# A change to a kernel

A Trainium2 kernel in Tile. Each change is traced through the code before it is run; then its result is given, and at the end why.

## The inputs

From the reference program:

~~~python
kernel_name = 'mk_gnn_preln_d1_gnn_r8_3a1a56'
_drawn_inputs = setup_inputs
def setup_inputs(seed: int=0):
    np.random.seed(seed)
    _w = jnp.asarray
    def _rec_inputs():
        import jax
        import jax.numpy as jnp
        _gk = jax.random.key(seed)
        x = -0.0009044 + 1 * jax.random.normal(jax.random.fold_in(_gk, 1), (12500, 32), jnp.float32)
        src = jax.random.randint(jax.random.fold_in(_gk, 2), (400000,), 0, 12500, jnp.int32)
        dst = jax.random.randint(jax.random.fold_in(_gk, 3), (400000,), 0, 12500, jnp.int32)
        _o = jnp.argsort(dst, stable=True)
        src = src[_o]
        dst = dst[_o]
        edge_attr_32 = 0.000196303 + 1.00016 * jax.random.normal(jax.random.fold_in(_gk, 11), (400000, 32), jnp.float32)
        return (x, src, dst, edge_attr_32)
    x, src, dst, edge_attr_32 = _rec_inputs()
    def _L0_gnn_setup():
        import jax, jax.numpy as jnp
        import numpy as np
        N_NODES = 6250
        N_EDGES = 100000
        X_DIM = 32
        E_DIM = 32
        HID = 64
        OUT = 32
        key = jax.random.key(seed)
        ks = jax.random.split(key, 6)
        x = jax.random.normal(ks[0], (N_NODES, X_DIM), dtype=jnp.float32)
        edge_index = jax.random.randint(ks[1], (2, N_EDGES), 0, N_NODES, dtype=jnp.int64)
        edge_attr = jax.random.normal(ks[2], (N_EDGES, E_DIM), dtype=jnp.float32)
        in_dim = 2 * X_DIM + E_DIM
        W1 = jax.random.normal(ks[3], (in_dim, HID), dtype=jnp.float32) * (1.0 / np.sqrt(in_dim))
        b1 = jnp.zeros((HID,), dtype=jnp.float32)
        W2 = jax.random.normal(ks[4], (HID, OUT), dtype=jnp.float32) * (1.0 / np.sqrt(HID))
        b2 = jnp.zeros((OUT,), dtype=jnp.float32)
        return {'x': x, 'edge_index': edge_index, 'edge_attr': edge_attr, 'W1': W1, 'b1': b1, 'W2': W2, 'b2': b2}
    _L0_gnn_all = _L0_gnn_setup()
    _L0_gnn_in = {k: v for k, v in _L0_gnn_all.items() if k in ('W1', 'b1', 'W2', 'b2')}
    del _L0_gnn_all
    return {'x': x, 'src': src, 'dst': dst, 'edge_attr_32': edge_attr_32, 'L0_gnn_W1': _L0_gnn_in['W1'], 'L0_gnn_b1': _L0_gnn_in['b1'], 'L0_gnn_W2': _L0_gnn_in['W2'], 'L0_gnn_b2': _L0_gnn_in['b2']}
def setup_inputs(seed=0):
    import zlib
    import numpy as np
    out = dict(_drawn_inputs(seed))
    spreads = {'L0_gnn_b1': (0.0, 0.1), 'L0_gnn_b2': (0.0, 0.1)}
    factors = {}
    for name, (base, spread) in spreads.items():
        noise = np.random.default_rng([zlib.crc32(name.encode()), seed]).standard_normal(out[name].shape)
        drawn = base * np.exp(spread * noise) if base else spread * noise
        out[name] = jnp.asarray(drawn.astype(out[name].dtype))
    for name, factor in factors.items():
        out[name] = (out[name] * factor).astype(out[name].dtype)
    return out
~~~

## The kernel

This version passes the check below. Parts that the changes do not touch are left out, as marked.

~~~python
from contextlib import ExitStack
import concourse.bass as bass
import concourse.tile as tile
from concourse import mybir
from concourse.masks import make_identity
from concourse._compat import with_exitstack
F32 = mybir.dt.float32
F32R = mybir.dt.float32r
F16 = mybir.dt.float16
BF16 = mybir.dt.bfloat16
I32 = mybir.dt.int32
AF = mybir.ActivationFunctionType
# ... lines 13 to 15 left out
PSUM = bass.MemoryType.PSUM
# ... lines 17 to 21 left out
P = 128
N = 12500
E = 400000
D = 32
HID = 64
NT = 98
NP = P * NT
NS = 4
W = 32
ROWS = 24
SHIFT = 8
C = 512
J = C // P
K = C // D
HALF = K // 2
NCH = 196
# ... lines 38 to 42 left out
LOAD = 4
A1 = 7
A0 = NT // A1
MM = 4
MMC = range(2, NCH - 2)
# ... lines 48 to 50 left out
SOME = 3
AHEAD = 4
BLOCK = 14
NB = NCH // BLOCK
FIRST = 16
LATE = NCH - 8
PIECE = 2 * A0
GP = 3
HELD = {0: (3, 'b1'), 2: (3, 'b2'), 4: (3, 'b3'), 6: (3, 'n0'), 8: (2, 'ht'), 10: (2, 'tr'), 12: (2, 'ea'), 14: (2, 'of'), 16: (2, 'lv'), 18: (2, 'a2'), 20: (2, 'a3'), 22: (2, 'b0')}
SOON = {(3, 0): 'a0', (3, 6): 'a2', (4, 0): 'a3', (4, 6): 'b0', (5, 0): 'b1', (5, 6): 'b2'}
ROUND = 12582912.0
LOW = 1e30
BY_ACT = range(A1 - 3, A1)
ZERO = 392
WEIGHTS = 6 * HID + D + P + 1
EPS = 1e-5
def ap(t, offset, dims):
    return bass.AP(tensor=t.tensor, offset=t.offset + offset, ap=dims)
@with_exitstack
def gnn_kernel(ctx, tc, x, src, src_mm, src_t, dst, dst_ext, lo, lo_c, ends_b, edge_attr, weights, w1, w2, b2, out):
    nc = tc.nc
    const = ctx.enter_context(tc.tile_pool(name="const", bufs=1))
    dram = ctx.enter_context(tc.tile_pool(name="dram", bufs=1, space=DRAM))
    gathered = ctx.enter_context(tc.tile_pool(name="gathered", bufs=14))
    h_d = dram.tile([NP, D], F32, name="h_d")
    q_d = dram.tile([NP, HID], F32, name="q_d")
    pen_d = dram.tile([EP], BF16, name="pen_d")
    top_d = dram.tile([NP, D], F32, name="top_d")
# ... lines 79 to 81 left out
    src_i = const.tile([P, NCH, K], I32, name="src_i")
    nc.sync.dma_start(src_i[:, :MMC.start].rearrange("p c t -> p (c t)"), src[:, :MMC.start * K])
    xs = const.tile([P, NT, D], F32, name="xs")
    x_rows = x
# ... lines 86 to 116 left out
    w1a = wt[:, 4 * HID:5 * HID]
    w1c = wt[:, 5 * HID:6 * HID]
    w2x = wt[:, 6 * HID:6 * HID + D]
    b2r = wt[:, 6 * HID + D:6 * HID + D + P]
    b1c = wt[:, 6 * HID + D + P:WEIGHTS]
# ... lines 122 to 124 left out
    lane = const.tile([P, 1], F32, name="lane")
    nc.gpsimd.iota(lane, pattern=[[0, 1]], base=0, channel_multiplier=1, allow_small_or_imprecise_dtypes=True)
    sound = const.tile([P, 1], F32, name="sound")
# ... lines 128 to 131 left out
    general_i = const.tile([1, 1], I32, name="general_i")
    late_lo = const.tile([P, NCH - 1 - LATE], F32, name="late_lo")
    def gather(c):
        n = min(K - MM * (c in MMC), (SE - c * C) // D) - (c in MMX)
        parts = []
        for k in range(0, n, SOME):
            parts.append(gathered.tile([P, SOME, D], F32, name="gh"))
            for i in range(min(SOME, n - k)):
                ins = nc.gpsimd.indirect_dma_start(
                    out=parts[-1][:, i, :], out_offset=None, in_=h_d[:, :],
                    in_offset=bass.IndirectOffsetOnAxis(ap=src_i[:, c, k + i:k + i + 1], axis=0))
                hold(c, k + i, ins)
        return parts
    early = ctx.enter_context(tc.tile_pool(name="early", bufs=2))
    raws = []
    def raw_gather(i):
        raws.append(early.tile([P, HALF, D], F32, name="xg", bufs=3))
        for k in range(HALF):
            nc.gpsimd.indirect_dma_start(
                out=raws[i][:, k, :], out_offset=None, in_=x[:, :],
                in_offset=bass.IndirectOffsetOnAxis(ap=src_i[:, i // 2, i % 2 * HALF + k:i % 2 * HALF + k + 1],
                                                    axis=0))
    for i in range(3):
        raw_gather(i)
    early_ps = ctx.enter_context(tc.tile_pool(name="early_ps", bufs=1, space=PSUM))
# ... lines 157 to 168 left out
    def hold(c, i, ins):
        at = HELD.get(i + c % 2 * (K - MM))
        if at and c // 2 - at[0] >= 0:
            waiting.append((ins, (c // 2 - at[0], at[1])))
        if (c, i) in SOON:
            waiting.append((ins, (0, SOON[c, i])))
    waiting = []
    hts = {}
    loaded_b, ats = {}, {}
    def group(out, of, last=None):
        nc.vector.tensor_scalar(out, of, 1.0 / A0, 0.5 / A0 - 0.5, op0=ALU.mult, op1=ALU.add)
        nc.vector.tensor_scalar(out, out, ROUND, None, op0=ALU.add)
        nc.vector.tensor_scalar(out if last is None else last, out, ROUND, None, op0=ALU.subtract)
# ... lines 182 to 192 left out
    def load_key_x(c):
        if c in MMX:
            two = early.tile([P, ZERO], F32R, name="zero", bufs=1)
# ... lines 196 to 199 left out
    def one_hot_x(c):
        if c in MMX:
            key, mask, spaces = extras[c]
            for k in range(0, A1, 2):
                if k:
                    spaces.append(early.tile([P, HALF, D], F32R, name="xg", bufs=3).rearrange("p k d -> p (k d)"))
# ... lines 206 to 221 left out
            hots[c] = early.tile([P, A1, MM * P], F32R, name="hot", bufs=2)
# ... lines 223 to 243 left out
    def tile(c, m):
        if c not in MMC or m == MM and c not in MMX:
            return
        if m == 0:
            mm_rows[c] = early.tile([P, MM, D], F32, name="gm", bufs=6)
        if m < MM:
            hot = [hots[c][:, k, m * P:(m + 1) * P] for k in range(A1)]
            mask, row = masks[c][:, m], mm_rows[c][:, m]
        else:
            _, mask, spaces = extras.pop(c)
            hot = [spaces[k // 2][:, k % 2 * P:(k % 2 + 1) * P] for k in range(A1)]
            row = gh[c][-1][:, SOME - 1]
        po = early_ps.tile([P, C], F32, name="pv", bufs=3)[:, :D * A0]
        for k in range(A1):
            for part in range(2):
                ins = nc.tensor.matmul(po, hot[k], hs[:, part, k].rearrange("p f a -> p (f a)"),
                                 start=(k == 0 and part == 0), stop=(k == A1 - 1 and part == 1))
        if m == 0 and c % 2 == 0:
            passes(c // 2 - 2, "n0", ins)
        passes(c // 2 - 1, "ab"[c % 2] + str(m), ins)
        of_group = po.rearrange("p (f a) -> p f a", a=A0)
        one = early.tile([P, D, A0], F32, name="one", bufs=2)
        nc.vector.tensor_tensor(one, of_group, mask[:, None, :].to_broadcast([P, D, A0]), op=ALU.mult)
        nc.vector.tensor_reduce(row, one, axis=AX.X, op=ALU.max)
    turned = set()
    def to_features(c, part):
        if c >= NCH or (c, part) in turned:
            return
        turned.add((c, part))
        if c not in hts:
            hts[c] = early.tile([P, K, D], F32, name="ht", bufs=4)
        ht = hts[c]
        n = min(K - MM * (c in MMC), (SE - c * C) // D)
        if part < J:
            r = slice(part * SOME, min((part + 1) * SOME, n))
            if r.start < n:
                nc.vector.transpose(ht[:, r].rearrange("p k e -> p (k e)"),
                                    gh[c][part][:, :r.stop - r.start].rearrange("p k f -> p (k f)"))
        elif c in MMC:
            nc.vector.transpose(ht[:, n:].rearrange("p k e -> p (k e)"),
                                mm_rows.pop(c).rearrange("p k f -> p (k f)"))
        else:
            for k in range(J, len(gh[c])):
                r = slice(k * SOME, min((k + 1) * SOME, n))
                nc.vector.transpose(ht[:, r].rearrange("p k e -> p (k e)"),
                                    gh[c][k][:, :r.stop - r.start].rearrange("p k f -> p (k f)"))
            if n < K:
                nc.vector.memset(ht[:, n:], 0.0)
# ... lines 292 to 297 left out
    def make_block(b):
        di, dn, lo_b, hi_b = loaded_b.pop(b)
        at = ats[b] = early.tile([P, NS * BLOCK, J], F32, name="at")
# ... lines 301 to 306 left out
        nc.vector.scalar_tensor_tensor(at, at, 1.0, step, op0=ALU.add, op1=ALU.mult)
        nc.vector.tensor_tensor(wide, hi_b, lo_b, op=ALU.subtract)
        nc.vector.tensor_reduce(bad[:, b, 1:2], wide, axis=AX.X, op=ALU.max)
    with tc.tile_pool(name="nodes", bufs=1) as pool, tc.tile_pool(name="nodes_ps", bufs=2, space=PSUM) as ps:
# ... lines 311 to 319 left out
        shares = [(pool.tile([P, 2, PIECE], F32, name=f"st{k}"), r) for k, r in enumerate(pieces)]
        def total(out, of):
            nc.vector.tensor_reduce(out, of, axis=AX.X, op=ALU.add)
        def norm_1(st, sq, h, of):
            n = of.shape[1]
            total(st[:, 0, :n], of)
            nc.vector.scalar_tensor_tensor(h, st[:, 0, :n, None].to_broadcast([P, n, D]), -1.0 / D, of,
                                           op0=ALU.mult, op1=ALU.add)
            nc.scalar.activation(sq, h, AF.Square)
        def norm_2(st, sq):
            n = sq.shape[1]
            total(st[:, 1, :n], sq)
            nc.scalar.activation(st[:, 0, :n], st[:, 1, :n], AF.Sqrt, scale=1.0 / D, bias=eps)
        def norm_3(st, h):
            n = h.shape[1]
            nc.vector.reciprocal(st[:, 1, :n], st[:, 0, :n])
            nc.vector.scalar_tensor_tensor(h, h, 0.0, st[:, 1, :n, None].to_broadcast([P, n, D]),
                                           op0=ALU.max, op1=ALU.mult)
        raw_st, raw_sq = {}, {}
        def raw_1(i):
            raw_st[i] = early.tile([P, 2, HALF], F32, name="xt", bufs=2)
            if i // 2 not in hts:
                hts[i // 2] = early.tile([P, K, D], F32, name="ht", bufs=4)
            raw_sq[i] = hts[i // 2][:, i % 2 * HALF:(i % 2 + 1) * HALF]
# ... lines 344 to 350 left out
        for k in (0, 1, GP, 2):
            st, r = shares[k]
            norm_1(st, sq[:, r], h[:, r], xs[:, r])
        for st, r in shares:
            norm_2(st, sq[:, r])
        for st, r in shares:
# ... lines 357 to 360 left out
        steps = [[(k, min(4, NT - k)) for k in range(t, min(t + 16, NT), 4)] for t in range(0, NT, 16)]
        hts_q = []
        def q_transpose(i):
            fours = steps[i]
            rows = fours[0][1] * D
            hp = ps.tile([P, 4, P], F32, name="hp")
            for j, (k, n) in enumerate(fours):
                nc.tensor.transpose(hp[:n * D, j], h[:, k:k + n].rearrange("p t f -> p (t f)"), ident)
            hts_q.append(pool.tile([P, 4, P], F32, name="hq", bufs=2))
            nc.vector.tensor_copy(hts_q[i][:rows, :len(fours)], hp[:rows, :len(fours)])
        def q_multiply(i):
            fours = steps[i]
            qs = pool.tile([P, 16, HID], F32, name="qs", bufs=4)
            for j in range(0, len(fours), 2):
                two = fours[j:j + 2]
                pp = ps.tile([P, 8, HID], F32, name="pp", bufs=2)
                for m, (k, n) in enumerate(two):
                    nc.tensor.matmul(pp[:, 4 * m:4 * m + n].rearrange("p t o -> p (t o)"), hts_q[i][:n * D, j + m],
                                     wq[:n * D, :n * HID], start=True, stop=True)
                k, n = two[0][0] - fours[0][0], sum(n for _, n in two)
                nc.scalar.activation(qs[:, k:k + n], pp[:, :n], AF.Copy)
            k, n = fours[0][0], sum(n for _, n in fours)
            nc.sync.dma_start(q_v[:, k:k + n], qs[:, :n])
        def parts_of(k):
            r = pieces[k]
            g = slice(r.start // A0, r.stop // A0)
            return [h[:, r].rearrange("p (g a) f -> p g a f", a=A0)] + \
                [hs[:, part, g].rearrange("p g f a -> p g a f") for part in range(2)]
        def split_1(k):
            hr, h1, _ = parts_of(k)
            nc.scalar.activation(h1, hr, AF.Copy)
        def split_2(k):
            hr, h1, h2 = parts_of(k)
            nc.vector.tensor_tensor(h2, hr, h1, op=ALU.subtract)
# ... lines 395 to 399 left out
        group(key, sp, key16)
        nc.sync.dma_start(key_d.rearrange("(p e) -> p e", p=P), key16)
        load_keys(MMC.start, nc.sync)
        de = pool.tile([P, EP // P + 1], I32, name="de")
# ... lines 404 to 423 left out
        nc.vector.tensor_tensor(late_lo, start[:, 0:1].to_broadcast([P, NCH - 1 - LATE]), lo_w[:, LATE:NCH - 1],
                                op=ALU.subtract)
        nc.vector.tensor_tensor(below, start[:, None, :].to_broadcast([P, NCH // 2, 2]), lo_w.rearrange("p (c x) -> p c x", x=2)[:, :, 0:1]
                                .to_broadcast([P, NCH // 2, 2]), op=ALU.subtract)
        pen = pool.tile([P, EP // P], BF16, name="pen")
        for k in range(0, EP // P, EP // P // 4):
            r = slice(k, k + EP // P // 4)
            nc.vector.tensor_tensor(pen[:, r], de[:, k + 1:k + 1 + EP // P // 4], de[:, r], op=ALU.not_equal)
            nc.scalar.activation(pen[:, r], pen[:, r], AF.Copy, scale=-LOW)
        nc.sync.dma_start(pen_d.rearrange("(p e) -> p e", p=P), pen)
    ea_v = edge_attr.rearrange("s f e -> (s f) e")
    with tc.tile_pool(name="edges", bufs=3) as pool, tc.tile_pool(name="edges_ps", bufs=1, space=PSUM) as ps:
        loaded = {}
        wide = {}
        windows = {}
        ofs = {}
        bases = {}
        banks = {}
        fetched, spans = {}, {}
        late_x = {}
        late = {}
        edges = {}
        q_two = ap(q_d, 0, [[HID, NP - SHIFT], [SHIFT * HID, 2], [1, HID]])
        def load_edges(c):
            if c < NCH:
                n = min(LOAD, NCH - c) * C
                edges[c] = pool.tile([P, LOAD * C], F32, name="ea", bufs=2)
                nc.sync.dma_start(edges[c][:, :n], ea_v[:, c * C:c * C + n])
        def load_wide(t, of, c, n, queue):
            if c:
                queue.dma_start(t[:, :n], ap(of[0], of[1] + c * C, [[S, NS], [0, D], [1, n]]))
            else:
                for s in range(NS):
                    queue.dma_start(t[s * D:(s + 1) * D, :n], ap(of[0], of[1] + s * S, [[0, D], [1, n]]))
        def load(c, queue=nc.scalar):
            if c % LOAD == 0:
                n = min(LOAD, NCH - c) * C
                if c not in edges:
                    load_edges(c)
                ea = edges.pop(c)
                db = pool.tile([P, LOAD * C], I32, name="db", bufs=2)
                pb = pool.tile([P, LOAD * C], BF16, name="pb", bufs=2)
                if c:
                    load_wide(db, (dst_ext, 1), c, n, queue)
                    load_wide(pb, (pen_d, 0), c, n, queue)
                wide[c] = db, pb
                for k in range(c, min(c + LOAD, NCH)):
                    loaded[k] = [t[:, (k - c) * C:(k - c + 1) * C] for t in (ea, db, pb)]
            if c % 2 == 0:
                _, base = nc.values_load_multi_w_load_instructions(
                    lo_i[0:1, c:c + 2], engines=[SP], min_val=0, max_val=N,
                    skip_runtime_bounds_check_because="dst is a node, or N where the host pads")
                for k in range(2):
                    bases[c + k] = base[k * NS:(k + 1) * NS]
# ... lines 478 to 490 stand in the diff
                nc.scalar.activation(spans[c // 2], fetched.pop(c // 2), AF.Copy)
# ... lines 492 to 499 stand in the diff
            return last
        def blocks(c):
            return min(J, -(-(SE - c * C) // P))
        def leave_1(c, sm):
            px = early_ps.tile([P, C], F32, name="pv", bufs=3).rearrange("p (j q) -> p j q", j=J)
            n = blocks(c)
            for j in range(n):
                passes(c // 2 + 1, "tr", nc.tensor.transpose(px[:, j, :], sm[:, j * P:(j + 1) * P], ident))
            so = pool.tile([P, J, P], F32, name="so", bufs=2)
            nc.vector.tensor_tensor(so[:, :n], px[:, :n], b2r[:, None, :].to_broadcast([P, n, P]), op=ALU.add)
            return so
        def leave_2(c, sos, last):
            n = 1 + (c < NCH - 2)
            pw = early_ps.tile([P, C], F32, name="pv", bufs=3)[:, :n * 2 * D]
            for x in range(2):
                to = x % n * 2 * D
                for j in range(blocks(c + x)):
                    for g in range(2):
                        ins = nc.tensor.matmul(pw[g * 2 * W:(g + 1) * 2 * W, to:to + 2 * D],
                                         last[x][:, j, 2 * g:2 * g + 2].rearrange("p s w -> p (s w)"),
                                         sos[x][:, j, g * 2 * D:(g + 1) * 2 * D], start=(j == 0 and x < n),
# ... lines 521 to 532 stand in the diff
            for x in range(2):
# ... lines 534 to 541 stand in the diff
        def rows_of(i, r, spaces):
# ... lines 543 to 562 stand in the diff
            nc.gpsimd.indirect_dma_start(
                out=ew, out_offset=None, in_=out[:, :],
                in_offset=bass.IndirectOffsetOnAxis(ap=at[:, NCH - 2 - LATE:], axis=0))
# ... lines 566 to 581 stand in the diff
            return ins
        def edges_into(c):
            if c < NCH:
                two = [ps.tile([P, 2, C], F32, name=f"ph{k}") for k in range(NS // 2)]
                ph = [two[s // 2][:, s % 2] for s in range(NS)]
                banks[c] = two
                passes(c // 2 - 1, "ea", into_ph(ph, [(w1c, loaded[c + x][0]) for x in range(2)], True, False))
                return ph
        def windows_into(c, ph):
# ... lines 591 to 596 stand in the diff
        for c in range(2, AHEAD):
            load(c)
        load_wide(wide[0][1], (pen_d, 0), 0, LOAD * C, nc.sync)
        one_hots_act(3)
        tile(2, 0)
        raw_1(3)
        one_hots(3, 0, 2)
        tile(2, 1)
        raw_2(3)
        one_hots(3, 2, BY_ACT.start)
        mask_of(3)
        raw_3(3)
        tile(2, 2)
        make_block(0)
        tile(2, 3)
        for c in range(2):
            window_hots(c)
        nc.scalar.dma_start(ap(top_d, 0, [[NT * D, P], [ZERO, NT * D // ZERO], [1, ZERO]]),
                            zero[:, None, :].to_broadcast([P, NT * D // ZERO, ZERO]))
        tile(3, 0)
        ph = edges_into(0)
        for k in range(2, 4):
            gh[k] = gather(k)
        for k in range(J):
            to_features(2, k)
        to_features(2, J)
        tile(3, 1)
        to_features(3, 0)
        tile(3, 2)
        windows_into(0, ph)
        for k in range(2, 4):
# ... lines 628 to 634 stand in the diff
            for k in range(c + AHEAD, min(c + AHEAD + 2, NCH)):
                load(k)
            b_next = (c + 3 * AHEAD) // BLOCK
            if c % LOAD and b_next < NB and b_next not in ats and b_next not in loaded_b:
# ... lines 639 to 695 stand in the diff
                tile(a, 2)
            if c:
                to_features(a, 2)
                tile(a, 3)
            one_hots_act(a + 2)
            load_keys(a + KEYS)
            load_key_x(b + 2)
            if c:
# ... lines 704 to 719 stand in the diff
            one_hots(a + 2, 2, BY_ACT.start)
            mask_of(a + 2)
            one_hot_x(b)
# ... lines 723 to 736 stand in the diff
            if (c + 4) % BLOCK == 0 and (c + 4) // BLOCK < NB:
                make_block((c + 4) // BLOCK)
# ... lines 739 to 753 stand in the diff
            if c == (NB - 1) * BLOCK + 2:
                bp = early_ps.tile([P, C], F32, name="pv", bufs=3)[:, 0:1]
                nc.tensor.matmul(bp, ones_p, worst, start=True, stop=True)
                nc.vector.tensor_copy(general_i, bp[0:1])
                nc.vector.tensor_scalar(sound, bp, 1.0, 1.0, op0=ALU.min, op1=ALU.subtract)
                late_i, late_o = late_rows()
            if c == (NB - 1) * BLOCK:
                nc.vector.tensor_scalar(bad[:, :NB, 1], bad[:, :NB, 1], float(ROWS), None, op0=ALU.is_ge)
                own = lo_i.rearrange("p (c x) s -> p c x s", x=2)
                half = NCH // 4
                for k in range(2):
                    r = slice(k * half, (k + 1) * half)
                    gap = early.tile([P, NS * BLOCK, J], F32, name="step", bufs=1).rearrange("p a b -> p (a b)")
                    gap = gap[0:1, :half * NS].rearrange("p (c s) -> p c s", s=NS)
                    nc.vector.tensor_tensor(gap, own[:, r, 1], own[:, r, 0], op=ALU.subtract)
                    nc.vector.tensor_scalar(gap, gap, float(SHIFT), None, op0=ALU.is_lt)
                    nc.vector.tensor_reduce(bad[0:1, NB + 3, k:k + 1], gap, axis=AX.XY, op=ALU.max)
                    n = half - k
                    nc.vector.tensor_tensor(gap[:, :n], own[:, r.start + 1:r.start + 1 + n, 0], own[:, r.start:r.start + n, 0],
                                            op=ALU.subtract)
                    nc.vector.tensor_scalar(gap[:, :n], gap[:, :n], float(SHIFT + W - 1), None, op0=ALU.is_gt)
                    nc.vector.tensor_reduce(bad[0:1, NB + 4, k:k + 1], gap[:, :n], axis=AX.XY, op=ALU.max)
                near = bad[0:1, NB:NB + 3].rearrange("p a b -> p (a b)")
                for k, of in enumerate(((NCH - 3, 0), (NCH - 2, LATE))):
                    nc.vector.tensor_tensor(near[:, k * (NS - 1):(k + 1) * (NS - 1)], lo_i[:, of[0], :NS - 1],
                                            lo_i[:, of[1], 1:], op=ALU.subtract)
                nc.vector.tensor_scalar(near, near, float(-W), None, op0=ALU.is_gt)
                worst = pool.tile([P, 1], F32, name="worst", bufs=1)
                nc.vector.tensor_reduce(worst, bad, axis=AX.XY, op=ALU.max)
        for ins, at in waiting:
            if at not in passed:
# ... lines 785 to 796 stand in the diff
        with tc.If(flag > 0):
            with tc.tile_pool(name="general", bufs=1) as gp, tc.tile_pool(name="general_ps", bufs=1, space=PSUM) as ps:
                acc_v = acc_d.rearrange("(p t) f -> p (t f)", p=P)
                nc.vector.memset(acc, 0.0)
                nc.sync.dma_start(acc_v, acc.rearrange("p t f -> p (t f)"))
                lower = gp.tile([P, P], F32, name="lower")
                nc.gpsimd.iota(lower, pattern=[[-1, P]], base=0, channel_multiplier=1,
                               allow_small_or_imprecise_dtypes=True)
                nc.vector.tensor_scalar(lower, lower, 0.0, None, op0=ALU.is_gt)
                w1f = gp.tile([3 * D, HID], F32, name="w1f")
                nc.sync.dma_start(w1f, w1)
                w2f = gp.tile([HID + 1, D], F32, name="w2f")
                nc.sync.dma_start(w2f[:HID], w2)
                nc.sync.dma_start(w2f[HID:], b2[None, :])
                hid = gp.tile([HID + 1, P], F32, name="hid1")
                nc.vector.memset(hid[HID:], 1.0)
                dst_t = dst_ext[1:1 + EP].rearrange("(s t p) -> s t p", s=NS, p=P)
                ea_t = edge_attr.rearrange("s f (t p) -> s t f p", p=P)
                with tc.For_i(0, TS, 1) as i:
                    for s in range(NS):
                        d_ap = dst_t[s, bass.ds(i, 1), :]
                        dc = gp.tile([P, 1], I32, name="dc")
                        dr = gp.tile([P, P], I32, name="dr")
                        sc = gp.tile([P, 1], I32, name="sc")
                        nc.sync.dma_start(dc, d_ap.rearrange("o p -> p o"))
                        nc.sync.dma_start(dr, d_ap.to_broadcast([P, P]))
                        nc.sync.dma_start(sc, src_t[s, bass.ds(i, 1), :].rearrange("o p -> p o"))
                        xg = gp.tile([P, 2 * D], F32, name="xg")
                        for k, idx in ((0, sc), (1, dc)):
                            nc.gpsimd.indirect_dma_start(
                                out=xg[:, k * D:(k + 1) * D], out_offset=None, in_=h_d[:, :],
                                in_offset=bass.IndirectOffsetOnAxis(ap=idx[:, :1], axis=0))
                        xt = gp.tile([3 * D, P], F32, name="xt")
                        nc.sync.dma_start(xt[2 * D:], ea_t[s, bass.ds(i, 1)].rearrange("o f p -> (o f) p"))
                        pg = ps.tile([2 * D, P], F32, name="pg")
                        nc.tensor.transpose(pg, xg, ident)
                        nc.vector.tensor_copy(xt[:2 * D], pg)
                        p1 = ps.tile([HID, P], F32, name="p1")
                        nc.tensor.matmul(p1, w1f, xt, start=True, stop=True)
                        nc.scalar.activation(hid[:HID], p1, AF.Relu, bias=b1c[:HID])
                        p2 = ps.tile([P, D], F32, name="p2")
                        nc.tensor.matmul(p2, hid, w2f, start=True, stop=True)
# ... lines 839 to 847 left out
                        nc.vector.tensor_tensor(sb, sb, eq[:, :, None].to_broadcast([P, P, D]), op=ALU.mult)
                        top = gp.tile([P, D], F32, name="top")
                        nc.vector.tensor_reduce(top, sb.rearrange("p j f -> p f j"), axis=AX.X, op=ALU.max)
                        nc.vector.tensor_tensor(eq, eq, lower, op=ALU.mult)
                        rep = gp.tile([P, 1], F32, name="rep")
                        nc.vector.tensor_reduce(rep, eq, axis=AX.X, op=ALU.max)
                        nc.vector.scalar_tensor_tensor(rep, rep, float(NP), dcf, op0=ALU.mult, op1=ALU.add)
                        to = gp.tile([P, 1], I32, name="to")
                        nc.vector.tensor_copy(to, rep)
                        old = gp.tile([P, D], F32, name="old")
                        nc.gpsimd.indirect_dma_start(
                            out=old, out_offset=None, in_=acc_d[:, :],
                            in_offset=bass.IndirectOffsetOnAxis(ap=dc[:, :1], axis=0))
                        nc.vector.tensor_tensor(top, top, old, op=ALU.max)
                        nc.gpsimd.indirect_dma_start(
                            out=acc_d[:, :], out_offset=bass.IndirectOffsetOnAxis(ap=to[:, :1], axis=0),
                            in_=top, in_offset=None, bounds_check=NP - 1, oob_is_err=False)
                nc.sync.dma_start(acc.rearrange("p t f -> p (t f)"), acc_v)
                nc.scalar.dma_start(part, h_v)
                nc.vector.tensor_tensor(acc, acc, part, op=ALU.max)
                nc.vector.tensor_tensor(acc, acc, xs, op=ALU.add)
                nc.sync.dma_start(out_v, acc)
def kernel(x, src, dst, edge_attr_32, L0_gnn_W1, L0_gnn_b1, L0_gnn_W2, L0_gnn_b2):
# ... lines 871 to 873 left out
    x, src, dst, ea = (np.asarray(a) for a in (x, src, dst, edge_attr_32))
    xp = np.zeros((NP, D), x.dtype)
    xp[:N] = x
    def stripes(a, fill):
# ... lines 878 to 880 left out
    sp = stripes(src, 0)
    dp = stripes(dst, N)
    dn = np.full((NS, S), N, dst.dtype)
    dn[:, :SE - 1] = dp[:, 1:SE]
    dn[:, SE - 1] = NP
    ep = stripes(ea, 0)
    sc = np.ascontiguousarray(sp.reshape(NS, NCH, K, D).transpose(1, 2, 0, 3).reshape(NCH, K, P))
    sm = np.concatenate([sc[MMC.start:MMC.stop, K - MM:].reshape(-1),
                         sc[MMX.start:MMX.stop:MMX.step, K - MM - 1].reshape(-1)])
    w1, w2 = np.asarray(L0_gnn_W1), np.asarray(L0_gnn_W2)
    wt = np.zeros((P, WEIGHTS), w1.dtype)
    for a in range(4):
        g = slice(a * D, (a + 1) * D)
        wt[g, a * HID:(a + 1) * HID] = w1[D:2 * D]
        wt[g, 4 * HID:5 * HID] = w1[:D]
        wt[g, 5 * HID:6 * HID] = w1[2 * D:]
        wt[:, 6 * HID + (1 + a) * D:6 * HID + (2 + a) * D] = np.asarray(L0_gnn_b2)
    for a in range(2):
        g = slice(a * HID, (a + 1) * HID)
        wt[g, 6 * HID:6 * HID + D] = w2
        wt[g, WEIGHTS - 1] = np.asarray(L0_gnn_b1)
    arrays = {
        "x": xp,
        "src": np.ascontiguousarray(sc.transpose(2, 0, 1).reshape(P, NCH * K)),
        "src_mm": np.ascontiguousarray(sm.reshape(P, TILES + len(MMX))),
        "src_t": sp.reshape(NS, TS, P),
        "dst": np.ascontiguousarray(np.stack([a.reshape(NS, NB, BLOCK, J, P) for a in (dp, dn)])
                                    .transpose(5, 2, 0, 1, 3, 4).reshape(P, NB, 2, NS * BLOCK, J)),
        "dst_ext": np.concatenate([np.full(1, N, dst.dtype), dp.reshape(-1)]),
        "lo": np.ascontiguousarray(dp[:, ::C]),
        "lo_c": np.ascontiguousarray(dp[:, ::C].T),
        "ends": np.ascontiguousarray(np.stack([dp[:, np.minimum(np.arange(0, S, C), (NCH - 2) * C)], dp[:, np.minimum(np.arange(C, S + 1, C), SE) - 1]])
# ... lines 913 to 920 left out
    args = [
        nc.dram_tensor(f"in_{name}", a.shape, mybir.dt.from_np(a.dtype), kind="ExternalInput").ap()
        for name, a in arrays.items()
    ]
    args.append(nc.dram_tensor("out_0", (NP, D), F32, kind="ExternalOutput").ap())
# ... lines 926 to 929 left out
~~~

## The check

Each version is built for the chip and then run in the instruction-level simulator with its race detector on. The run must end, and the outputs must be finite and agree with the reference within bounds. A version can fail by a data race, a semaphore race, a deadlock, NaN or inf, wrong values, a read of memory that it has not written, or a refusal by the build. The simulator fills memory that was never written with NaN and refuses most reads of bytes that still belong to an earlier tile. Tile gives a tile its slot at its first write; tiles of one tag take their slots in the order in which the code first writes them, while other ready work may be reordered; a deadlock over slots is found when the kernel is built.

## Change 1, to the kernel above

~~~diff
--- before.py
+++ after.py
@@ -478,13 +478,16 @@
                 fetched[c // 2] = pool.tile([P, 2, HID], F32, name="qf", bufs=3)
                 for s in range(NS):
                     nc.sync.dma_start(fetched[c // 2][s * W:(s + 1) * W], q_two[bass.ds(bases[c][s], W)])
-            if LATE <= c < NCH - 1:
-                if c % 2 == 0:
-                    late_x[c] = pool.tile([P, 2, 2, D], F32, name="xw", bufs=4)
+            windows[c] = bases.pop(c)
+        def late_load(c, x, k):
+            if c not in late_x:
+                late_x[c] = pool.tile([P, 2, 2, D], F32, name="xw", bufs=4)
+            for i, t in enumerate((x_rows, h_d)[:1 + (c < NCH - 2)]):
+                nc.sync.dma_start(late_x[c][k * W:(k + 1) * W, i, x, :], t[bass.ds(windows[c + x][k], W), :])
+        def late_loads(c):
+            for x in range(1 + (c < NCH - 2)):
                 for k in range(NS):
-                    for i, t in enumerate((x_rows, h_d)):
-                        nc.sync.dma_start(late_x[c - c % 2][k * W:(k + 1) * W, i, c % 2, :], t[bass.ds(bases[c][k], W), :])
-            windows[c] = bases.pop(c)
+                    late_load(c, x, k)
         def window_hots(c):
             if c % 2 == 0:
                 spans[c // 2] = pool.tile([P, 2, HID], F32, name="qw", bufs=2)
@@ -492,8 +495,9 @@
             of = ofs[c] = pool.tile([P, C], F32, name="of", bufs=3)
             nc.scalar.activation(of, loaded[c][1], AF.Square, bias=below[:, c // 2, c % 2:c % 2 + 1])
             nc.scalar.activation(of, of, AF.Relu, bias=ones, scale=-1.0)
-        def lasts(c):
-            last = pool.tile([P, J, NS, W], F32, name="last", bufs=2)
+        def lasts(c, last=None):
+            if last is None:
+                last = pool.tile([P, J, NS, W], F32, name="last", bufs=2)
             at = ats[c // BLOCK].rearrange("p (s c) j -> p s c j", s=NS)[:, :, c % BLOCK].rearrange("p s j -> p j s")
             nc.vector.tensor_tensor(last, count_ps[:, None, None, :].to_broadcast([P, J, NS, W]),
                                     at[:, :, :, None].to_broadcast([P, J, NS, W]), op=ALU.is_equal)
@@ -521,12 +525,7 @@
                                          stop=(j == blocks(c + x) - 1 and x >= 2 - n))
             passes(c // 2 + 1, "lv", ins)
             if c >= LATE:
-                late[c] = ow = pool.tile([P, 2, D], F32, name="ow", bufs=4)
-                pw = pw.rearrange("p (x k f) -> p x k f", k=2, f=D)
-                for s in range(NS):
-                    g = slice(s * W, (s + 1) * W)
-                    nc.vector.tensor_tensor(ow[g, :n], pw[g, :, s % 2], late_x[c][g, 1, :n], op=ALU.max)
-                nc.vector.tensor_tensor(ow[:, :n], ow[:, :n], late_x[c][:, 0, :n], op=ALU.add)
+                late[c] = pw.rearrange("p (x k f) -> p x k f", k=2, f=D)
                 return
             wo = pool.tile([P, 4 * D], F32, name="wo")
             nc.scalar.activation(wo, pw, AF.Copy)
@@ -534,8 +533,28 @@
                 base = windows.pop(c + x)
                 for s in range(NS):
                     g = slice(s * W, s * W + ROWS)
-                    nc.sync.dma_start(top_d[bass.ds(base[s], ROWS), :],
-                                      wo[g, (2 * x + s % 2) * D:(2 * x + s % 2 + 1) * D])
+                    ins = nc.sync.dma_start(top_d[bass.ds(base[s], ROWS), :],
+                                            wo[g, (2 * x + s % 2) * D:(2 * x + s % 2 + 1) * D])
+                    if c == LATE - 2:
+                        apart(ins, "stripes", before.get(s))
+                        before[s] = ins
+                        late_load(LATE, x, s)
+        before = {}
+        def apart(ins, group, after=None):
+            tc.declare_no_dep(ins.ins, group=group, keep=[after.ins] if after is not None else [],
+                              reason="the rows of two stripes, or of two late windows, are not the same")
+            tc.add_to_no_dep_group(group, ins.ins)
+        def late_rows_of(c):
+            pw, n = late[c], 1 + (c < NCH - 2)
+            late[c] = ow = pool.tile([P, 2, D], F32, name="ow", bufs=4)
+            for s in range(NS):
+                g = slice(s * W, (s + 1) * W)
+                nc.vector.tensor_tensor(ow[g, :n], pw[g, :, s % 2], late_x[c][g, n - 1, :n],
+                                        op=ALU.max if n == 2 else ALU.add)
+            if n == 2:
+                nc.vector.tensor_tensor(ow[:, :n], ow[:, :n], late_x[c][:, 0, :n], op=ALU.add)
+            else:
+                nc.vector.tensor_tensor(ow[:, 0], ow[:, 0], ew, op=ALU.max)
         top_v = top_d.rearrange("(p t) f -> p t f", p=P)
         out_v = out.rearrange("(p t) f -> p t f", p=P)
         shares = {}
@@ -543,20 +562,24 @@
             shares[i] = r, [t.rearrange("p (t f) -> p t f", f=D)[:, :r.stop - r.start] for t in spaces]
             for t, of in zip(shares[i][1], (top_v, h_v)):
                 nc.sync.dma_start(t, of[:, r])
-        def finish_1(i):
-            t, of_h = shares[i][1]
+        def finish(i):
+            r, (t, of_h) = shares.pop(i)
             nc.vector.tensor_tensor(t, t, of_h, op=ALU.max)
-        def finish_2(i):
-            r, (t, _) = shares.pop(i)
-            nc.gpsimd.tensor_tensor(t, t, xs[:, r], op=ALU.add)
+            nc.vector.tensor_tensor(t, t, xs[:, r], op=ALU.add)
             nc.sync.dma_start(out_v[:, r], t)
         def late_rows():
-            at = pool.tile([P, NCH - 1 - LATE], I32, name="late_i", bufs=1)
+            k = NCH - 1 - LATE
+            at = pool.tile([P, k], I32, name="late_i", bufs=1)
             nc.vector.tensor_scalar(at, late_lo, -1.0, None, op0=ALU.mult)
-            to = pool.tile([P, NCH - 1 - LATE], I32, name="late_o", bufs=1)
-            near = pool.tile([P, NCH - 1 - LATE], F32, name="near", bufs=1)
+            to = pool.tile([P, k], I32, name="late_o", bufs=1)
+            near = pool.tile([P, k], F32, name="near", bufs=1)
+            other = pool.tile([P, k], F32, name="other", bufs=1)
+            nc.vector.memset(other[:, k - 1:], 0.0)
+            nc.vector.tensor_tensor(other[:, :k - 1], late_lo[:, :k - 1], late_lo[:, 1:], op=ALU.subtract)
+            nc.vector.tensor_scalar(other[:, :k - 1], other[:, :k - 1], start[:, 0:1], 0.0, op0=ALU.add, op1=ALU.is_le)
             nc.vector.tensor_scalar(near, late_lo, lane, None, op0=ALU.add)
-            nc.vector.tensor_scalar(to, near, sound, lane, op0=ALU.mult, op1=ALU.add)
+            nc.vector.tensor_scalar(near, near, sound, lane, op0=ALU.mult, op1=ALU.add)
+            nc.vector.scalar_tensor_tensor(to, other, float(NP), near, op0=ALU.mult, op1=ALU.add)
             return at, to
         def rows_next(at):
             ew = pool.tile([P, D], F32, name="ew", bufs=1)
@@ -566,16 +589,14 @@
             return ew
         def late_out(c):
             ow = late.pop(c)
-            n = 1 + (c < NCH - 2)
-            k = c - LATE
-            if n == 1:
-                nc.vector.tensor_tensor(ow[:, 0], ow[:, 0], ew, op=ALU.max)
-            for x in range(n):
-                nc.gpsimd.indirect_dma_start(
-                    out=out[:, :], out_offset=bass.IndirectOffsetOnAxis(ap=late_o[:, k + x:k + x + 1], axis=0),
-                    in_=ow[:, x, :], in_offset=None)
-        def into_ph(ph, pairs, start, stop):
-            for s in range(NS):
+            for x in range(1 + (c < NCH - 2)):
+                k = c - LATE + x
+                nc.gpsimd.memset(idle, 0.0)
+                apart(nc.gpsimd.indirect_dma_start(
+                    out=out[:, :], out_offset=bass.IndirectOffsetOnAxis(ap=late_o[:, k:k + 1], axis=0),
+                    in_=ow[:, x, :], in_offset=None, bounds_check=NP - 1, oob_is_err=False), "late")
+        def into_ph(ph, pairs, start, stop, stripes=range(NS)):
+            for s in stripes:
                 g = slice(s * D, (s + 1) * D)
                 for x, (w, e) in enumerate(pairs):
                     ins = nc.tensor.matmul(ph[s][x * HID:(x + 1) * HID], w[g], e[g], start=start, stop=stop)
@@ -591,6 +612,30 @@
             if c < NCH:
                 passes(c // 2 - 1, "of", into_ph(ph, [(spans[c // 2][:, x], ofs.pop(c + x)) for x in range(2)],
                                                  False, False))
+        def relu(c):
+            hid = []
+            for of in banks.pop(c):
+                two = pool.tile([P, 2, C], F32, name="hid", bufs=2)
+                nc.scalar.activation(two, of, AF.Relu, bias=b1c)
+                hid += [two[:, k] for k in range(2)]
+            return hid
+        def second_layer(hid):
+            pv = [early_ps.tile([P, C], F32, name="pv", bufs=3) for x in range(2)]
+            for s in range(NS):
+                for x in range(2):
+                    g = slice(x * HID, (x + 1) * HID)
+                    nc.tensor.matmul(pv[x][s * D:(s + 1) * D], w2x[g], hid[s][g], start=True, stop=True)
+            return pv
+        def scan(c, pv, before):
+            found = []
+            for x in range(2):
+                if found:
+                    before = found[-1]
+                found.append(pool.tile([P, C], F32, name="sm", bufs=3))
+                n = blocks(c + x) * P
+                nc.vector.tensor_tensor_scan(found[-1][:, :n], loaded.pop(c + x)[2][:, :n], pv[x][:, :n],
+                                             -LOW if before is None else before[:, C - 1:C], op0=ALU.add, op1=ALU.max)
+            return found
         for c in range(2):
             load(c)
         load_wide(wide[0][0], (dst_ext, 1), 0, LOAD * C, nc.sync)
@@ -628,7 +673,7 @@
             window_hots(k)
         sm = None
         sms = []
-        for c in range(0, NCH, 2):
+        for c in range(0, NCH - 4, 2):
             a, b = c + 2, c + 3
             if c % LOAD:
                 load_edges(c + LOAD // 2 + AHEAD)
@@ -639,57 +684,37 @@
                 load_block(b_next)
             ht = [hts.pop(c + x).rearrange("p k e -> p (k e)") for x in range(2)]
             passes(c // 2, "ht", into_ph(ph, [(w1a, ht[x]) for x in range(2)], False, True))
-            hid = []
-            for of in banks.pop(c):
-                two = pool.tile([P, 2, C], F32, name="hid", bufs=2)
-                nc.scalar.activation(two, of, AF.Relu, bias=b1c)
-                hid += [two[:, k] for k in range(2)]
-            if c == NCH - 2:
-                flag = nc.values_load(general_i[0:1, 0:1], min_val=0, max_val=P)
+            hid = relu(c)
             if c:
                 one_hots_act(b)
                 one_hots(b, 0, 2)
             so = [leave_1(c - 2 + x, sms[x]) for x in range(2)] if c else []
-            if a == NCH - 2:
-                for k in (a, b):
-                    for part in range(J + 1):
-                        to_features(k, part)
             if c:
                 tile(a, 1)
-                if a < NCH - 2:
-                    to_features(a, 1)
+                to_features(a, 1)
             else:
                 tile(b, 3)
             ph = edges_into(a)
-            pv = [early_ps.tile([P, C], F32, name="pv", bufs=3) for x in range(2)]
-            for s in range(NS):
-                for x in range(2):
-                    g = slice(x * HID, (x + 1) * HID)
-                    nc.tensor.matmul(pv[x][s * D:(s + 1) * D], w2x[g], hid[s][g], start=True, stop=True)
+            pv = second_layer(hid)
             windows_into(a, ph)
-            def scan():
-                before, found = sm, []
-                for x in range(2):
-                    if found:
-                        before = found[-1]
-                    found.append(pool.tile([P, C], F32, name="sm", bufs=3))
-                    n = blocks(c + x) * P
-                    nc.vector.tensor_tensor_scan(found[-1][:, :n], loaded.pop(c + x)[2][:, :n], pv[x][:, :n],
-                                                 -LOW if before is None else before[:, C - 1:C], op0=ALU.add, op1=ALU.max)
-                return found
-            if c >= NCH - 4:
-                sms = scan()
-            if c and c < NCH - 2:
+            if c:
                 leave_2(c - 2, so, last)
-            if c == NCH - 4:
-                ew = rows_next(late_i)
-                late_out(LATE)
-                late_out(LATE + 2)
-            if c < NCH - 4:
-                sms = scan()
+            if c > LATE:
+                late_rows_of(c - 2)
+            if c == LATE:
+                db = pool.tile([P, LOAD * C], I32, name="db", bufs=2).bitcast(F32)
+                ea = pool.tile([P, LOAD * C], F32, name="ea", bufs=2)
+                old = src_i[:, MMC.start:LATE - 4].rearrange("p c t -> p (c t)").bitcast(F32)
+                half, n = LOAD * C // 2, (NT - 64) * D
+                rows_of(0, slice(0, 32), [db[:, :half], db[:, half:]])
+                rows_of(1, slice(32, 64), [ea[:, :half], ea[:, half:]])
+                rows_of(2, slice(64, NT), [old[:, :n], old[:, n:2 * n]])
+            if c == LATE + 2:
+                for k in range(c, NCH, 2):
+                    late_loads(k)
+            sms = scan(c, pv, sm)
             sm = sms[-1]
-            if c < NCH - 2:
-                last = [lasts(c + x) for x in range(2)]
+            last = [lasts(c + x) for x in range(2)]
             if c:
                 one_hots(b, 2, BY_ACT.start)
                 mask_of(b)
@@ -704,16 +729,13 @@
                 to_features(a, 3)
                 to_features(a, J)
             if c == LATE + 2:
-                hot = early.tile([P, A1, MM * P], F32R, name="hot", bufs=2).rearrange("p k e -> p (k e)").bitcast(F32)
-                n = (NT - 64) * D
-                rows_of(2, slice(64, NT), [hot[:, :n], hot[:, n:2 * n]])
-                finish_1(0)
+                finish(1)
             if c:
                 tile(b, 0)
                 to_features(b, 0)
             one_hots(a + 2, 0, 2)
             if c == LATE + 2:
-                finish_1(1)
+                finish(2)
             if c:
                 tile(b, 1)
             to_features(b, 1)
@@ -723,14 +745,10 @@
             if c:
                 tile(b, 2)
             to_features(b, 2)
-            if c == LATE:
-                half = LOAD * C // 2
-                db = pool.tile([P, LOAD * C], I32, name="db", bufs=2).bitcast(F32)
-                ea = pool.tile([P, LOAD * C], F32, name="ea", bufs=2)
-                rows_of(0, slice(0, 32), [db[:, :half], db[:, half:]])
-                rows_of(1, slice(32, 64), [ea[:, :half], ea[:, half:]])
             if c == LATE + 2:
-                finish_1(2)
+                lasts_2 = early.tile([P, A1, MM * P], F32R, name="hot", bufs=2).rearrange("p k e -> p (k e)").bitcast(F32)
+                lasts_2 = lasts_2[:, :4 * C].rearrange("p (x j s w) -> p x j s w", x=4, j=J, s=NS)
+                lasts_2 = [lasts(a + x, lasts_2[:, x]) for x in range(4)]
             if c == 2 * AHEAD:
                 places(FIRST, len(MMC))
                 places_x()
@@ -739,15 +757,13 @@
             for k in range(a + 2, min(a + 4, NCH)):
                 gh[k] = gather(k)
                 window_hots(k)
-            if c == LATE + 2:
-                nc.gpsimd.drain()
-                for i in range(3):
-                    finish_2(i)
             if c:
                 tile(b, 3)
             tile(b, MM)
             to_features(b, 3)
             to_features(b, J)
+            if c == LATE:
+                finish(0)
             tile(a + 2, 0)
             if a + 2 < NCH - 2:
                 to_features(a + 2, 0)
@@ -785,12 +801,46 @@
                 continue
             tc.add_manual_dep(ins.ins, passed[at].ins.name,
                               mybir.DependencyInfo(mybir.DependencyClass.Sync, mybir.DependencyReason.DATA))
-        leave_2(NCH - 4, so, last)
-        late_out(NCH - 4)
-        so = [leave_1(NCH - 2 + x, sms[x]) for x in range(2)]
-        last = [lasts(NCH - 2 + x) for x in range(2)]
-        leave_2(NCH - 2, so, last)
-        late_out(NCH - 2)
+        c = NCH - 4
+        idle = pool.tile([P, 1], F32, name="idle", bufs=1)
+        ew = rows_next(late_i)
+        late_out(LATE)
+        ht = [hts.pop(c + x).rearrange("p k e -> p (k e)") for x in range(2)]
+        into_ph(ph, [(w1a, ht[x]) for x in range(2)], False, True)
+        for x in range(2):
+            for part in range(J + 1):
+                to_features(c + 2 + x, part)
+        hid = relu(c)
+        so = [leave_1(c - 2 + x, sms[x]) for x in range(2)]
+        two = [ps.tile([P, 2, C], F32, name=f"ph{k}") for k in range(NS // 2)]
+        ph = [two[s // 2][:, s % 2] for s in range(NS)]
+        banks[c + 2] = two
+        ht = [hts.pop(c + 2 + x).rearrange("p k e -> p (k e)") for x in range(2)]
+        edge = [loaded[c + 2 + x][0] for x in range(2)]
+        of = [ofs.pop(c + 2 + x) for x in range(2)]
+        def first_layer(stripes):
+            into_ph(ph, [(w1c, edge[x]) for x in range(2)], True, False, stripes)
+            into_ph(ph, [(spans[c // 2 + 1][:, x], of[x]) for x in range(2)], False, False, stripes)
+            into_ph(ph, [(w1a, ht[x]) for x in range(2)], False, True, stripes)
+        first_layer(range(2))
+        pv = second_layer(hid)
+        sms = scan(c, pv, sm)
+        first_layer(range(2, NS))
+        leave_2(c - 2, so, last)
+        hid = relu(c + 2)
+        so = [leave_1(c + x, sms[x]) for x in range(2)]
+        pv = second_layer(hid)
+        late_rows_of(c - 2)
+        late_out(c - 2)
+        leave_2(c, so, lasts_2[:2])
+        sms = scan(c + 2, pv, sms[-1])
+        so = [leave_1(c + 2 + x, sms[x]) for x in range(2)]
+        leave_2(c + 2, so, lasts_2[2:])
+        late_rows_of(c)
+        late_out(c)
+        late_rows_of(c + 2)
+        late_out(c + 2)
+        flag = nc.values_load(general_i[0:1, 0:1], min_val=0, max_val=P)
     with tc.tile_pool(name="out", bufs=1) as pool:
         acc = pool.tile([P, NT, D], F32, name="acc")
         part = pool.tile([P, NT, D], F32, name="part")
~~~

### Trace

1. The diff, hunk by hunk.
   - `load`: the late window reads move into `late_load`/`late_loads` (tag `xw`, 4 slots). `windows[c] = bases.pop(c)` stays.
   - `lasts` takes an optional target.
   - `leave_2`: for `c >= LATE` it now keeps the PSUM view in `late[c]`. For `c == LATE - 2` the `top_d` stores go through `apart`, interleaved with `late_load(LATE, x, s)`. `late_rows_of` is new (tag `ow`).
   - `finish_1` and `finish_2` merge into `finish`, and the add moves from GpSimd to VectorE. `late_rows` gains `other`. `late_out` gains `bounds_check`, a memset of `idle` and `apart`.
   - `into_ph` gets `stripes`. `relu` and `second_layer` become functions, and `scan` moves out of the loop.
   - The loop ends at c = 190. `rows_of` moves earlier and uses `db`, `ea` and a piece of `src_i`. The `hot` slot now holds `lasts_2`.
   - The tail unrolls chunks 192 to 195; `flag` is loaded last.

2. Windows and late reads. Can `windows[c + x]` be missing? `load(k)` runs for k = c+4, c+5, so windows 188 and 189 exist from iteration 184. They are read in `leave_2(186)` at iteration 188. `late_loads` at c = 190 reads windows 190 to 194, and `load(194)` stands at the top of that iteration. About four pairs of register values are live, as in the steady state (c-2 to c+4). `xw` gets tiles 188, 190, 192, 194: four slots.

3. Chunk 194. `(x_rows, h_d)[:1]` writes only `[.., 0, 0, :]`. In `late_rows_of(194)`, n = 1, so the read is `late_x[c][g, 0, :1]` with op add, then max with `ew`. Nothing unwritten is read. Does dropping h change the value? `ew` is gathered from `out`, where `finish` put max(top, h) + x, so max(pw + x, ew) still contains h + x.

4. Unordered late writes. Consecutive windows overlap (32 rows from each chunk's lo), and order used to decide which value stayed. Do they still overlap? `at = -late_lo` is the destination row and `late_lo` is `start - lo`, so `start[:, 0]` is minus the row's place w in the window. `other` tests lo(k+1) - lo(k) - w <= 0, that is, row >= lo(k+1). With `sound` = -1, `near*sound + lane` gives the row, and `other*NP` adds 12544, which `bounds_check=NP - 1, oob_is_err=False` drops. Kept rows are [lo(k), min(lo(k)+32, lo(k+1))), disjoint for k = 188 to 194. Column 6 keeps its whole window through the memset of `other[:, k - 1:]` to 0.0. A row that goes on into chunk k+1 is that chunk's first row, so the correct write remains. Overlap between stripes is covered by the unchanged `near` test.

5. Operands of `late_rows`. `start[:, 0:1]` and 0.0 are legal scalars. `scalar_tensor_tensor` writes I32 in SBUF, as the earlier tensor_scalar did. Is `start` still alive at iteration 184? Its allocation is in left-out lines. The printed lines do not settle this.

6. `apart` for `top_d`. At c = 186, x = 1 of stripe s keeps `before[s]`, the x = 0 store of the same stripe; their 24-row windows may overlap and stay ordered. Different stripes hold distant nodes of a sorted list. How the builder carries older dependencies past a group is not printed.

7. `rows_of` at c = 188. `db` tiles: 188, 192, then the new one in 188's slot. The last readers of db 188 are `window_hots(190)` and `window_hots(191)`, at iteration 186. `ea` 188 is last read by `edges_into(190)`, earlier in iteration 188. Chunk 192 fills the other slot, and no later `db` or `ea` is made. `old` spans chunks 2 to 183: 182 × 16 = 2912 words, and 2 × 34 × 32 = 2176 are used. Gathers of those chunks were issued long before, and chunks 192 to 195 lie outside. The last `top_d` stores, from `leave_2(186)`, precede the reads in the code.

8. `finish` on VectorE reads `t`, `of_h` and `xs`, all SBUF. finish(0) stands at 188, finish(1) and finish(2) at 190, and `rows_next(late_i)` in the tail, so `out` is written before it is gathered. The `gpsimd.drain` goes with the GpSimd adds it stood before.

9. `lasts_2` in `hot` (2 slots). At 190, after `tile(b, 2)`, the live tiles are hots[192] and hots[193]. All of `tile(192, m)` stands earlier, so the new tile gets 192's slot while `tile(193, 3)` still reads 193's. Size: 4 × 4 × 4 × 32 = 2048 of 3584. `ats[13]` covers 182 to 195 and is made at c = 178.

10. Tail availability. `hts[192]`, `hts[193]`, `banks[192]`, `spans[97]` and `ofs[194]`, `ofs[195]` come from iteration 190; `gh[194]` and `gh[195]` were gathered there. For 195, if SE is 100000, n = 5: parts 0 and 1 transpose and the memset fills the rest. `ht` has 4 slots, and chunks 190 and 191 are consumed. `edge` is taken before `scan` pops `loaded`.

11. Ring `sm` (3 slots). scan(192) takes the slots of 189 and 190; `leave_1(190)` stands before it. scan(194) takes 191 and 192; their `leave_1` calls stand before it, and its `before` is 193. `so` (2): each pair's `leave_2` stands before the next pair. `hid` (2): `second_layer(hid)` for 192 precedes `relu(c + 2)`.

12. Ring `pv` (3 slots), where `pw` now outlives `leave_2`: px190, px191, pv192 twice, pw190, px192, px193, pv194 twice, pw192, px194, px195, pw194. Can pw190 block pv194? pw190 is freed by `late_rows_of(190)`, coded after `second_layer`, but it needs only pw190 and `xw`, nothing written into pv194. px192 and px193 are freed by the VectorE adds as well. pw192 with px194 and px195 fills three; pw194 needs `so` 194, whose add frees px194, and `late_rows_of(192)` waits on no later tile. No cycle.

13. PSUM groups. `first_layer` opens each `ph[s]` bank with start=True for x = 0 on partitions 0–63 and x = 1 on 64–127. By the Trainium skill's page on PSUM, the clear covers one bank on the quadrants written, so these two do not disturb each other. `ph0` is rewritten only after `relu(192)` read it. `late_rows_of` gives each VectorE instruction one PSUM input, within the limit stated there.

14. `ow` has 4 slots for 188 to 194. `ew` is assigned before the only call with n = 1. `idle` is created before the first `late_out`. The held gathers refer to passes up to index 95, none of them made after iteration 190, so shortening the loop loses none.

15. Weighing. No fault is certain. Two possible ones remain outside the printed lines: the pool of `start`, and how the no-dependency groups carry older waits. The riskiest new access is the unordered scatter to `out`; it is closed by `to` computed from `other` together with the bounds check, which makes the rows disjoint. The slot rings and the values of chunk 194 also close. The forecast is a pass.

Verdict before the run: it passes the check (chance of passing: 69 in 100).

### Result

The version passed the check.

## Why change 1 passed

A near version read memory that it had not written, or went out of bounds:

~~~text
RuntimeError: Attempt to read data for sbuf tensor xw_38742 (id: 4623) accessed memory that's uninitialized
~~~

From that version to this one:

~~~diff
--- before.py
+++ after.py
@@ -550,5 +550,5 @@
             for s in range(NS):
                 g = slice(s * W, (s + 1) * W)
-                nc.vector.tensor_tensor(ow[g, :n], pw[g, :, s % 2], late_x[c][g, 2 - n, :n],
+                nc.vector.tensor_tensor(ow[g, :n], pw[g, :, s % 2], late_x[c][g, n - 1, :n],
                                         op=ALU.max if n == 2 else ALU.add)
             if n == 2:
~~~

The pass depends most narrowly on the plane of `late_x[c]` that each late chunk reads. `late_load` walks `(x_rows, h_d)[:1 + (c < NCH - 2)]`: chunks 188, 190 and 192 get plane 0 (x) and plane 1 (h), while chunk 194 gets plane 0 only.

`late_rows_of` reads `late_x[c][g, n - 1, :n]`. With n = 2 that is h, combined by `ALU.max`, and x is added afterwards. With n = 1 it is x, combined by `ALU.add`, and `ew` supplies the rest: it is gathered from `out`, where `finish` stored max(top, h) + x. So chunk 194 needs no h.

The near version read `2 - n`. For n = 1 that is plane 1 of chunk 194's tile, which no line writes; the message names an `xw` tensor without its chunk, but for n = 2 the near version reads plane 0, which is written, so the tensor is chunk 194's. For n = 2 the same index would take x where h belongs, a value fault that this run did not report.

The deciding rule is the check's refusal of reads of unwritten memory, applied to the code's indices. `late_load`, `late_loads` and `late_rows_of` all come from this change; the earlier kernel loaded both planes for chunk 194 as well.

The trace in hindsight. The forecast was right. Step 3 decided it: chunk 194 writes "only `[.., 0, 0, :]`", the read with n = 1 is plane 0, and `ew` brings the missing h. It left unstated that n = 2 selects plane 1, which the same expression gives. Recounted, step 10 slips once: `hts[192]` is first written in iteration 188, by `to_features(a + 2, 0)`, and only completed in iteration 190; it is still ready for the tail. Step 5 rested on the left-out allocation of `start`, and step 6 on unprinted behaviour of the no-dependency groups; the pass settles both for the simulator, and says nothing about the chip. Step 10 took SE as 100000, which fits E / NS; its definition is left out.

To carry over. When a change stops loading one plane of a tile for the last chunk, evaluate the consumer's index expression for each value of its size variable, and check both that the plane is written and that it holds the operand the operation needs.
